# A sixth table on the one-hot matmul path, and a software-pipelined tile loop across the PE, ACT and DVE streams

A Trainium2 kernel in raw Bass, reviewed for correctness before it was run.

## The reference

~~~python
import numpy as np
import jax
import jax.numpy as jnp
def _softmax(x, axis=-1):
    return jax.nn.softmax(x, axis=axis)
def _gelu(x):
    return jax.nn.gelu(x, approximate=True)
def _silu(x):
    return jax.nn.silu(x)
def _sigmoid(x):
    return jax.nn.sigmoid(x)
def _layernorm(x, axis=-1, eps=1e-05):
    m = jnp.mean(x, axis=axis, keepdims=True)
    v = jnp.var(x, axis=axis, keepdims=True)
    return (x - m) / jnp.sqrt(v + eps)
def _scatter_add(tgt, idx, src, axis=0):
    return tgt.at[idx].add(src)
def _segment_sum(src, seg, n):
    return jax.ops.segment_sum(src, seg, n)
kernel_name = 'mk_dlrm_tower_d1_rec_r8_e68ca1'
def setup_inputs(seed: int=0):
    np.random.seed(seed)
    _w = jnp.asarray
    def _rec_inputs():
        import jax
        import jax.numpy as jnp
        _tk = jax.random.key(seed)
        ids = jnp.stack([jax.random.randint(jax.random.fold_in(_tk, 200 + f), (512,), 0, v, jnp.int32) for f, v in enumerate([1250, 12500, 125000, 12500, 1250, 1000, 12500, 12500, 1250, 12500, 1000, 12500, 12500, 1250, 1250, 1250, 1250, 1250, 1250, 1250, 1250, 1250, 1250, 1250, 1250, 12500])], axis=1)
        tbl_0 = 0.05 * jax.random.normal(jax.random.fold_in(_tk, 500 + 0), (1250, 128), jnp.float32)
        tbl_1 = 0.05 * jax.random.normal(jax.random.fold_in(_tk, 500 + 1), (12500, 128), jnp.float32)
        tbl_2 = 0.05 * jax.random.normal(jax.random.fold_in(_tk, 500 + 2), (125000, 128), jnp.float32)
        tbl_3 = 0.05 * jax.random.normal(jax.random.fold_in(_tk, 500 + 3), (12500, 128), jnp.float32)
        tbl_4 = 0.05 * jax.random.normal(jax.random.fold_in(_tk, 500 + 4), (1250, 128), jnp.float32)
        tbl_5 = 0.05 * jax.random.normal(jax.random.fold_in(_tk, 500 + 5), (1000, 128), jnp.float32)
        tbl_6 = 0.05 * jax.random.normal(jax.random.fold_in(_tk, 500 + 6), (12500, 128), jnp.float32)
        tbl_7 = 0.05 * jax.random.normal(jax.random.fold_in(_tk, 500 + 7), (12500, 128), jnp.float32)
        tbl_8 = 0.05 * jax.random.normal(jax.random.fold_in(_tk, 500 + 8), (1250, 128), jnp.float32)
        tbl_9 = 0.05 * jax.random.normal(jax.random.fold_in(_tk, 500 + 9), (12500, 128), jnp.float32)
        tbl_10 = 0.05 * jax.random.normal(jax.random.fold_in(_tk, 500 + 10), (1000, 128), jnp.float32)
        tbl_11 = 0.05 * jax.random.normal(jax.random.fold_in(_tk, 500 + 11), (12500, 128), jnp.float32)
        tbl_12 = 0.05 * jax.random.normal(jax.random.fold_in(_tk, 500 + 12), (12500, 128), jnp.float32)
        tbl_13 = 0.05 * jax.random.normal(jax.random.fold_in(_tk, 500 + 13), (1250, 128), jnp.float32)
        tbl_14 = 0.05 * jax.random.normal(jax.random.fold_in(_tk, 500 + 14), (1250, 128), jnp.float32)
        tbl_15 = 0.05 * jax.random.normal(jax.random.fold_in(_tk, 500 + 15), (1250, 128), jnp.float32)
        tbl_16 = 0.05 * jax.random.normal(jax.random.fold_in(_tk, 500 + 16), (1250, 128), jnp.float32)
        tbl_17 = 0.05 * jax.random.normal(jax.random.fold_in(_tk, 500 + 17), (1250, 128), jnp.float32)
        tbl_18 = 0.05 * jax.random.normal(jax.random.fold_in(_tk, 500 + 18), (1250, 128), jnp.float32)
        tbl_19 = 0.05 * jax.random.normal(jax.random.fold_in(_tk, 500 + 19), (1250, 128), jnp.float32)
        tbl_20 = 0.05 * jax.random.normal(jax.random.fold_in(_tk, 500 + 20), (1250, 128), jnp.float32)
        tbl_21 = 0.05 * jax.random.normal(jax.random.fold_in(_tk, 500 + 21), (1250, 128), jnp.float32)
        tbl_22 = 0.05 * jax.random.normal(jax.random.fold_in(_tk, 500 + 22), (1250, 128), jnp.float32)
        tbl_23 = 0.05 * jax.random.normal(jax.random.fold_in(_tk, 500 + 23), (1250, 128), jnp.float32)
        tbl_24 = 0.05 * jax.random.normal(jax.random.fold_in(_tk, 500 + 24), (1250, 128), jnp.float32)
        tbl_25 = 0.05 * jax.random.normal(jax.random.fold_in(_tk, 500 + 25), (12500, 128), jnp.float32)
        _rk = jax.random.fold_in(_tk, 7)
        r_dense_features = -0.000520686 + 1.00062 * jax.random.normal(jax.random.fold_in(_rk, 101), (512, 128), jnp.float32)
        W_top1 = 0.0405887 * jax.random.normal(jax.random.fold_in(_tk, 801), (607, 512), jnp.float32)
        W_top2 = 0.0441942 * jax.random.normal(jax.random.fold_in(_tk, 802), (512, 256), jnp.float32)
        W_top3 = 0.0625 * jax.random.normal(jax.random.fold_in(_tk, 803), (256, 1), jnp.float32)
        b_top1 = jnp.zeros((512,), jnp.float32)
        b_top2 = jnp.zeros((256,), jnp.float32)
        return (r_dense_features, ids, tbl_0, tbl_1, tbl_2, tbl_3, tbl_4, tbl_5, tbl_6, tbl_7, tbl_8, tbl_9, tbl_10, tbl_11, tbl_12, tbl_13, tbl_14, tbl_15, tbl_16, tbl_17, tbl_18, tbl_19, tbl_20, tbl_21, tbl_22, tbl_23, tbl_24, tbl_25, W_top1, b_top1, W_top2, b_top2, W_top3)
    r_dense_features, ids, tbl_0, tbl_1, tbl_2, tbl_3, tbl_4, tbl_5, tbl_6, tbl_7, tbl_8, tbl_9, tbl_10, tbl_11, tbl_12, tbl_13, tbl_14, tbl_15, tbl_16, tbl_17, tbl_18, tbl_19, tbl_20, tbl_21, tbl_22, tbl_23, tbl_24, tbl_25, W_top1, b_top1, W_top2, b_top2, W_top3 = _rec_inputs()
    def _L0_rec_setup():
        import jax, jax.numpy as jnp
        import numpy as np
        F = 26
        N = F + 1
        _TRIU_I, _TRIU_J = np.triu_indices(N, k=1)
        key = jax.random.key(seed)
        k1, k2 = jax.random.split(key)
        B, D = (2048, 128)
        dense_features = jax.random.normal(k1, (B, D), dtype=jnp.float32)
        sparse_features = jax.random.normal(k2, (B, F, D), dtype=jnp.float32)
        return {'dense_features': dense_features, 'sparse_features': sparse_features}
    _L0_rec_all = _L0_rec_setup()
    _L0_rec_in = {k: v for k, v in _L0_rec_all.items() if k in ()}
    del _L0_rec_all
    return {'r_dense_features': r_dense_features, 'ids': ids, 'tbl_0': tbl_0, 'tbl_1': tbl_1, 'tbl_2': tbl_2, 'tbl_3': tbl_3, 'tbl_4': tbl_4, 'tbl_5': tbl_5, 'tbl_6': tbl_6, 'tbl_7': tbl_7, 'tbl_8': tbl_8, 'tbl_9': tbl_9, 'tbl_10': tbl_10, 'tbl_11': tbl_11, 'tbl_12': tbl_12, 'tbl_13': tbl_13, 'tbl_14': tbl_14, 'tbl_15': tbl_15, 'tbl_16': tbl_16, 'tbl_17': tbl_17, 'tbl_18': tbl_18, 'tbl_19': tbl_19, 'tbl_20': tbl_20, 'tbl_21': tbl_21, 'tbl_22': tbl_22, 'tbl_23': tbl_23, 'tbl_24': tbl_24, 'tbl_25': tbl_25, 'W_top1': W_top1, 'b_top1': b_top1, 'W_top2': W_top2, 'b_top2': b_top2, 'W_top3': W_top3}
def reference(r_dense_features, ids, tbl_0, tbl_1, tbl_2, tbl_3, tbl_4, tbl_5, tbl_6, tbl_7, tbl_8, tbl_9, tbl_10, tbl_11, tbl_12, tbl_13, tbl_14, tbl_15, tbl_16, tbl_17, tbl_18, tbl_19, tbl_20, tbl_21, tbl_22, tbl_23, tbl_24, tbl_25, W_top1, b_top1, W_top2, b_top2, W_top3):
    import jax
    import jax.numpy as jnp
    def _L0_rec_ref(dense_features, sparse_features):
        import jax, jax.numpy as jnp
        import numpy as np
        F = 26
        N = F + 1
        _TRIU_I, _TRIU_J = np.triu_indices(N, k=1)
        combined = jnp.concatenate([dense_features[:, None, :], sparse_features], axis=1)
        interactions = jnp.einsum('bnd,bmd->bnm', combined, combined)
        interactions_flat = interactions[:, _TRIU_I, _TRIU_J]
        return jnp.concatenate([dense_features, interactions_flat], axis=1)
    e = jnp.stack([tbl_0[ids[:, 0]], tbl_1[ids[:, 1]], tbl_2[ids[:, 2]], tbl_3[ids[:, 3]], tbl_4[ids[:, 4]], tbl_5[ids[:, 5]], tbl_6[ids[:, 6]], tbl_7[ids[:, 7]], tbl_8[ids[:, 8]], tbl_9[ids[:, 9]], tbl_10[ids[:, 10]], tbl_11[ids[:, 11]], tbl_12[ids[:, 12]], tbl_13[ids[:, 13]], tbl_14[ids[:, 14]], tbl_15[ids[:, 15]], tbl_16[ids[:, 16]], tbl_17[ids[:, 17]], tbl_18[ids[:, 18]], tbl_19[ids[:, 19]], tbl_20[ids[:, 20]], tbl_21[ids[:, 21]], tbl_22[ids[:, 22]], tbl_23[ids[:, 23]], tbl_24[ids[:, 24]], tbl_25[ids[:, 25]]], axis=1)
    z = _L0_rec_ref(r_dense_features, e)
    z = z.reshape(z.shape[0], -1)
    h = jnp.concatenate([z, r_dense_features], axis=1)
    h = jnp.maximum(h @ W_top1 + b_top1, 0.0)
    h = jnp.maximum(h @ W_top2 + b_top2, 0.0)
    y = h @ W_top3
    return y
_drawn_inputs = setup_inputs
def setup_inputs(seed=0):
    import zlib
    import numpy as np
    out = dict(_drawn_inputs(seed))
    spreads = {'b_top1': (0.0, 0.1), 'b_top2': (0.0, 0.1)}
    factors = {}
    for name, (base, spread) in spreads.items():
        noise = np.random.default_rng([zlib.crc32(name.encode()), seed]).standard_normal(out[name].shape)
        drawn = base * np.exp(spread * noise) if base else spread * noise
        out[name] = jnp.asarray(drawn.astype(out[name].dtype))
    for name, factor in factors.items():
        out[name] = (out[name] * factor).astype(out[name].dtype)
    return out
~~~

## The kernel before

This version passed the check below.

~~~python
import numpy as np
import concourse.bass as bass
from concourse import mybir
from contextlib import ExitStack
FP32 = mybir.dt.float32
FP32R = mybir.dt.float32r
INT32 = mybir.dt.int32
ALU = mybir.AluOpType
ACT = mybir.ActivationFunctionType
P = 128
D = 128
TABLES = 26
FEATS = TABLES + 1
SLOT = 32
BATCH = 512
TILES = BATCH // P
H1, H2 = 512, 256
K2 = H1 // P
HOT_FIRST, HOT = 20, 5
HOT_ROWS = 1250
ROW_BLOCKS = 10
HOT_P = HOT_ROWS // ROW_BLOCKS
HOT_CUT = 112
ONES = 4
GATHERED = [f for f in range(TABLES) if not HOT_FIRST <= f < HOT_FIRST + HOT]
GROUP = 4
MEMBERS = [GATHERED[i:i + GROUP] for i in range(0, len(GATHERED), GROUP)]
GROUPS = len(MEMBERS)
FIRST_HALF = GROUPS // 2
SPLIT = MEMBERS[FIRST_HALF][0]
QUAD = P // SLOT
GRAMS = P // QUAD
PER_BANK = 4
CHUNK_BANKS = 2
CHUNK = PER_BANK * CHUNK_BANKS
CHUNKS = GRAMS // CHUNK
STARS = FEATS - 1
STEPS = -(-STARS // QUAD)
def runs(members):
    out = []
    for i, f in enumerate(members):
        if out and f == out[-1][1] + out[-1][2]:
            out[-1][2] += 1
        else:
            out.append([i, f, 1])
    return out
def build(nc, ids, hot_ids, tables, dense, w1, b1, w2, b2, w3, out):
    ctx = ExitStack()
    with ctx:
        def sb(name, shape, dt=FP32):
            return ctx.enter_context(nc.sbuf_tensor(name, shape, dt))
        def ps(name, shape):
            return ctx.enter_context(nc.psum_tensor(name, shape, FP32))
        def sem(name):
            return ctx.enter_context(nc.semaphore(name))
        ids_half = [sb("ids_first", [P, SPLIT], INT32), sb("ids_second", [P, TABLES - SPLIT], INT32)]
        rows = sb("rows", [P, TABLES, D])
        dense_rows = sb("dense_rows", [P, TILES, D])
        hot_ids_all = sb("hot_ids_all", [HOT_P, HOT, BATCH], INT32)
        hot_rows = sb("hot_rows", [HOT_P, HOT, ROW_BLOCKS, D])
        hot_hi = [sb(f"hot_hi_{i}", [HOT_P, ROW_BLOCKS, D], FP32R) for i in range(2)]
        hot_lo = [sb(f"hot_lo_{i}", [HOT_P, ROW_BLOCKS, D], FP32R) for i in range(2)]
        onehot = [sb(f"onehot_{i}", [HOT_P, BATCH], FP32R) for i in range(ONES)]
        row_no_int = sb("row_no_int", [HOT_P, ROW_BLOCKS], INT32)
        row_no = sb("row_no", [HOT_P, ROW_BLOCKS])
        hotT = sb("hotT", [D, HOT, TILES, P])
        ident = sb("ident", [P, P])
        denseT = sb("denseT", [D, TILES, P])
        denseT_now = sb("denseT_now", [D, P])
        featT = sb("featT", [D, P, SLOT])
        dots = sb("dots", [P, STEPS, P])
        w_dense = sb("w_dense", [P, 2, H1])
        w_dsum = sb("w_dsum", [P, H1])
        w_dots = sb("w_dots", [P, STEPS, H1])
        w_mid = sb("w_mid", [P, K2, H2])
        b1_col = sb("b1_col", [P, K2])
        b2_all = sb("b2_all", [P, H2])
        w3_all = sb("w3_all", [P, H2])
        h1 = sb("h1", [P, H1])
        h1T = sb("h1T", [P, K2, P])
        h2 = sb("h2", [P, H2])
        h2w = sb("h2w", [P, H2])
        y_now = sb("y_now", [P, 1])
        y_all = sb("y_all", [P, TILES])
        turned = [ps("turned_even", [P, GROUP, P]), ps("turned_odd", [P, GROUP, P])]
        gram = [ps("gram_even", [P, CHUNK_BANKS, P * PER_BANK]), ps("gram_odd", [P, CHUNK_BANKS, P * PER_BANK])]
        layer = ps("layer", [P, H1])
        h1_turned = ps("h1_turned", [P, K2, P])
        hot_sum = [layer[:, :], h1_turned[:, :, :].rearrange("p k b -> p (k b)")]
        ids_ready = [sem("ids_ready_first"), sem("ids_ready_second")]
        dense_loaded = sem("dense_loaded")
        gathered = [sem(f"gathered_{j}") for j in range(GROUPS)]
        hot_ids_loaded = [sem(f"hot_ids_loaded_{h}") for h in range(HOT)]
        hot_loaded = [sem(f"hot_loaded_{h}") for h in range(HOT)]
        row_no_made = sem("row_no_made")
        row_no_ready = sem("row_no_ready")
        hi_ready = sem("hi_ready")
        lo_ready = sem("lo_ready")
        onehot_ready = sem("onehot_ready")
        onehot_used = sem("onehot_used")
        hotT_ready = sem("hotT_ready")
        tile_hot = sem("tile_hot")
        ident_zero = sem("ident_zero")
        ident_ready = sem("ident_ready")
        w_zeroed = sem("w_zeroed")
        wd_loaded = sem("wd_loaded")
        wdots_loaded = sem("wdots_loaded")
        wmid_loaded = sem("wmid_loaded")
        small_loaded = sem("small_loaded")
        wsum_ready = sem("wsum_ready")
        dense_turned = sem("dense_turned")
        denseT_ready = sem("denseT_ready")
        tile_dense = sem("tile_dense")
        pads_zeroed = sem("pads_zeroed")
        turned_done = sem("turned_done")
        feat_vec = sem("feat_vec")
        feat_act = sem("feat_act")
        gram_done = sem("gram_done")
        dots_vec = sem("dots_vec")
        dots_act = sem("dots_act")
        l1_done = sem("l1_done")
        h1_ready = sem("h1_ready")
        h1_turned_done = sem("h1_turned_done")
        h1T_ready = sem("h1T_ready")
        l2_done = sem("l2_done")
        h2_ready = sem("h2_ready")
        y_ready = sem("y_ready")
        y_stored = sem("y_stored")
        out_written = sem("out_written")
        ids_tiled = ids.rearrange("(p t) f -> p t f", t=TILES)
        ids_src = [ids_tiled[:, :, 0:SPLIT], ids_tiled[:, :, SPLIT:TABLES]]
        half_groups = [range(0, FIRST_HALF), range(FIRST_HALF, GROUPS)]
        EVENS, ODDS = (GROUPS + 1) // 2, GROUPS // 2
        featT_by_feat = featT[:, :, :].rearrange("d b n -> d n b")
        dots_cols = dots[:, :, :].rearrange("p k (c a b s) -> p s c k a b", s=QUAD, c=CHUNKS, a=CHUNK_BANKS)
        def spread(copy, s, c):
            src = gram[c % 2][SLOT * s:SLOT * (s + 1), :, 0:PER_BANK * QUAD * FEATS].rearrange(
                "n a (b e m) -> n e m a b", b=PER_BANK, e=QUAD)
            for r in range(QUAD):
                ks = len(range(r, STARS, QUAD))
                last = copy(dots_cols[SLOT * r:SLOT * (r + 1), s, c, 0:ks],
                            src[:, s, r:r + QUAD * (ks - 1) + 1:QUAD])
            return last
        block = ctx.enter_context(nc.Block())
        @block.sync
        def _(sp):
            def load_hot(i):
                table = tables[HOT_FIRST + i].rearrange("(p c) d -> p c d", c=ROW_BLOCKS)
                sp.dma_start(hot_ids_all[:, i, :], hot_ids[i:i + 1, :].broadcast_to([HOT_P, BATCH])).then_inc(
                    hot_ids_loaded[i], 16)
                for part in (slice(0, HOT_CUT), slice(HOT_CUT, HOT_P)):
                    sp.dma_start(hot_rows[part, i, :, :], table[part]).then_inc(hot_loaded[i], 16)
            sp.dma_start(ids_half[0][:, :], ids_src[0][:, 0, :]).then_inc(ids_ready[0], 16)
            load_hot(0)
            sp.dma_start(ids_half[1][:, :], ids_src[1][:, 0, :]).then_inc(ids_ready[1], 16)
            sp.dma_start(dense_rows[:, :, :], dense.rearrange("(p t) d -> p t d", t=TILES)).then_inc(dense_loaded, 16)
            for i in range(1, HOT):
                load_hot(i)
            sp.dma_start(w_dense[:, 0, :], w1[0:D, :]).then_inc(wd_loaded, 16)
            sp.dma_start(w_dense[:, 1, :], w1[w1.shape[0] - D:, :]).then_inc(wd_loaded, 16)
            sp.wait_ge(w_zeroed, 1)
            row = D
            for m in range(STARS):
                k, r, n = m // QUAD, m % QUAD, FEATS - 1 - m
                sp.dma_start(w_dots[SLOT * r + m + 1:SLOT * r + FEATS, k, :], w1[row:row + n, :]).then_inc(
                    wdots_loaded, 16)
                row += n
            sp.dma_start(b1_col[:, :], b1.rearrange("(c p o) -> p c o", p=P, o=1),
                         allow_slow_non_contiguous=True).then_inc(small_loaded, 16)
            sp.dma_start(b2_all[:, :], b2.rearrange("(o n) -> o n", o=1).broadcast_to([P, H2])).then_inc(small_loaded, 16)
            sp.dma_start(w3_all[:, :], w3.rearrange("n o -> o n").broadcast_to([P, H2])).then_inc(small_loaded, 16)
            sp.dma_start(w_mid[:, :, :], w2.rearrange("(c p) n -> p c n", p=P)).then_inc(wmid_loaded, 16)
            with sp.Fori(1, TILES) as t:
                for h in range(2):
                    sp.wait_ge(w_zeroed, 1)
                    for j in half_groups[h]:
                        sp.wait_ge(gathered[j], 16 * len(MEMBERS[j]) * t)
                    sp.dma_start(ids_half[h][:, :], ids_src[h][:, bass.ds(t, 1), :]).then_inc(ids_ready[h], 16)
            sp.wait_ge(y_stored, TILES)
            sp.dma_start(out.rearrange("(p t) o -> p (t o)", t=TILES), y_all[:, :]).then_inc(out_written, 16)
            sp.wait_ge(out_written, 16)
        @block.gpsimd
        def _(pool):
            nc.gpsimd.memset(ident[:, :], 0.0).then_inc(ident_zero, 1)
            pool.wait_ge(ident_zero, 1)
            nc.gpsimd.affine_select(out=ident[:, :], in_=ident[:, :], compare_op=ALU.not_equal, fill=1.0, base=0,
                                    pattern=[[-1, P]], channel_multiplier=1).then_inc(ident_ready, 1)
            nc.gpsimd.iota(row_no_int[:, :], pattern=[[1, ROW_BLOCKS]], base=0,
                           channel_multiplier=ROW_BLOCKS).then_inc(row_no_made, 1)
            def gather(j):
                h = int(j >= FIRST_HALF)
                for f in MEMBERS[j]:
                    col = f - h * SPLIT
                    pool.indirect_dma_start(rows[:, f, :], None, tables[f],
                                            bass.IndirectOffsetOnAxis(ap=ids_half[h][:, col:col + 1], axis=0)
                                            ).then_inc(gathered[j], 16)
            for j in range(GROUPS):
                if j in (0, FIRST_HALF):
                    pool.wait_ge(ids_ready[int(j > 0)], 16)
                gather(j)
            with pool.Fori(1, TILES) as t:
                for j in range(GROUPS):
                    read = pool.snap(GROUPS * (t - 1) + j + 1)
                    if j in (0, FIRST_HALF):
                        landed = pool.snap(16 * (t + 1))
                    pool.wait_ge(ident_ready, 1)
                    if j in (0, FIRST_HALF):
                        pool.wait_ge(ids_ready[int(j > 0)], landed)
                    pool.wait_ge(turned_done, read)
                    gather(j)
        @block.tensor
        def _(pe):
            pe.wait_ge(dense_loaded, 16)
            pe.wait_ge(ident_ready, 1)
            for t in range(TILES):
                last = nc.tensor.transpose(turned[0][:, t, :], dense_rows[:, t, :], ident[:, :])
            last.then_inc(dense_turned, 1)
            pe.wait_ge(denseT_ready, 1)
            pe.wait_ge(pads_zeroed, 1)
            def hot(i):
                pe.wait_ge(hi_ready, i + 1)
                pe.wait_ge(lo_ready, i + 1)
                if i >= 2:
                    pe.wait_ge(hotT_ready, i - 1)
                for c in range(ROW_BLOCKS):
                    pe.wait_ge(onehot_ready, ROW_BLOCKS * i + c + 1)
                    ones = onehot[(ROW_BLOCKS * i + c) % ONES][:, :]
                    nc.tensor.matmul(hot_sum[i % 2], hot_hi[i % 2][:, c, :], ones, start=c == 0, stop=False)
                    last = nc.tensor.matmul(hot_sum[i % 2], hot_lo[i % 2][:, c, :], ones, start=False,
                                            stop=c == ROW_BLOCKS - 1)
                    last.then_inc(onehot_used, 1)
            def tile(t, first):
                for j in range(GROUPS):
                    if first and j < HOT:
                        hot(j)
                    pe.wait_ge(gathered[j], 16 * len(MEMBERS[j]) * (t + 1))
                    if j % 2 == 0 and not (first and j == 0):
                        pe.wait_ge(feat_vec, EVENS * t + j // 2)
                    if j % 2 == 1 and not (first and j == 1):
                        pe.wait_ge(feat_act, ODDS * t + j // 2)
                    for i, f in enumerate(MEMBERS[j]):
                        last = nc.tensor.transpose(turned[j % 2][:, i, :], rows[:, f, :], ident[:, :])
                    last.then_inc(turned_done, 1)
                pe.wait_ge(tile_dense, t + 1)
                pe.wait_ge(tile_hot, t + 1)
                pe.wait_ge(feat_vec, EVENS * (t + 1))
                pe.wait_ge(feat_act, ODDS * (t + 1))
                for c in range(CHUNKS):
                    if not (first and c < 2):
                        done = CHUNKS * t + max(c - 1, 0)
                        pe.wait_ge(dots_vec, done)
                        pe.wait_ge(dots_act, done)
                    for a in range(CHUNK_BANKS):
                        for b in range(PER_BANK):
                            g = CHUNK * c + PER_BANK * a + b
                            cols = QUAD * FEATS
                            last = nc.tensor.matmul(
                                gram[c % 2][:, a, cols * b:cols * (b + 1)].rearrange("p (s n) -> p s n", s=QUAD),
                                featT[:, QUAD * g:QUAD * (g + 1), :], featT[:, QUAD * g:QUAD * (g + 1), 0:FEATS], start=True, stop=True)
                    last.then_inc(gram_done, 1)
                if first:
                    pe.wait_ge(wsum_ready, 1)
                    pe.wait_ge(wdots_loaded, 16 * STARS)
                    pe.wait_ge(wmid_loaded, 16)
                nc.tensor.matmul(layer[:, :], denseT_now[:, :], w_dsum[:, :], start=True, stop=False)
                pe.wait_ge(dots_vec, CHUNKS * (t + 1))
                pe.wait_ge(dots_act, CHUNKS * (t + 1))
                for k in range(STEPS):
                    kp = SLOT * len(range(QUAD * k, min(QUAD * (k + 1), STARS)))
                    last = nc.tensor.matmul(layer[:, :], dots[0:kp, k, :], w_dots[0:kp, k, :], start=False,
                                            stop=k == STEPS - 1)
                last.then_inc(l1_done, 1)
                pe.wait_ge(h1_ready, t + 1)
                for k in range(K2):
                    last = nc.tensor.transpose(h1_turned[:, k, :], h1[:, P * k:P * (k + 1)], ident[:, :])
                last.then_inc(h1_turned_done, 1)
                pe.wait_ge(h1T_ready, t + 1)
                for k in range(K2):
                    last = nc.tensor.matmul(layer[:, 0:H2], h1T[:, k, :], w_mid[:, k, :], start=k == 0,
                                            stop=k == K2 - 1)
                last.then_inc(l2_done, 1)
            tile(0, True)
            with pe.Fori(1, TILES) as t:
                tile(t, False)
        @block.scalar
        def _(act):
            def hot_part(i):
                act.wait_ge(hot_loaded[i], 32)
                if i >= 2:
                    act.wait_ge(onehot_used, ROW_BLOCKS * (i - 1))
                nc.scalar.copy(hot_hi[i % 2][:, :, :], hot_rows[:, i, :, :]).then_inc(hi_ready, 1)
                if i >= 1:
                    hot_out(i - 1)
            def hot_out(i):
                act.wait_ge(onehot_used, ROW_BLOCKS * (i + 1))
                nc.scalar.copy(hotT[:, i, :, :].rearrange("d t b -> d (t b)"), hot_sum[i % 2]).then_inc(hotT_ready, 1)
            def tile(t, first):
                if not first:
                    act.wait_ge(gram_done, CHUNKS * t)
                else:
                    hot_part(0)
                    act.wait_ge(pads_zeroed, 1)
                for j in range(GROUPS):
                    if first and j + 1 < HOT:
                        hot_part(j + 1)
                    if j % 2 == 0:
                        continue
                    act.wait_ge(turned_done, GROUPS * t + j + 1)
                    for i, f, n in runs(MEMBERS[j]):
                        last = nc.scalar.copy(featT_by_feat[:, 1 + f:1 + f + n], turned[1][:, i:i + n, :])
                    last.then_inc(feat_act, 1)
                if first:
                    hot_out(HOT - 1)
                    act.wait_ge(hotT_ready, HOT)
                nc.scalar.copy(featT_by_feat[:, 1 + HOT_FIRST:1 + HOT_FIRST + HOT],
                               hotT[:, :, bass.ds(t, 1), :].rearrange("d i t b -> d i (t b)")).then_inc(tile_hot, 1)
                if not first:
                    act.wait_ge(l1_done, t)
                for c in range(CHUNKS):
                    act.wait_ge(gram_done, CHUNKS * t + c + 1)
                    spread(nc.scalar.copy, 2, c)
                    spread(nc.scalar.copy, 3, c).then_inc(dots_act, 1)
                if first:
                    act.wait_ge(small_loaded, 16 * 3)
                act.wait_ge(h1_turned_done, t + 1)
                if not first:
                    act.wait_ge(l2_done, t)
                for k in range(K2):
                    last = nc.scalar.activation(h1T[:, k, :], h1_turned[:, k, :], ACT.Relu, bias=b1_col[:, k:k + 1])
                last.then_inc(h1T_ready, 1)
            tile(0, True)
            with act.Fori(1, TILES) as t:
                tile(t, False)
        @block.vector
        def _(dve):
            dve.wait_ge(row_no_made, 1)
            nc.vector.tensor_copy(row_no[:, :], row_no_int[:, :]).then_inc(row_no_ready, 1)
            dve.wait_ge(row_no_ready, 1)
            nc.vector.memset(w_dots[:, :, :], 0.0).then_inc(w_zeroed, 1)
            nc.vector.memset(featT[:, :, FEATS:SLOT], 0.0).then_inc(pads_zeroed, 1)
            dve.wait_ge(dense_turned, 1)
            nc.vector.tensor_copy(denseT[:, :, :], turned[0][:, :, :]).then_inc(denseT_ready, 1)
            dve.wait_ge(denseT_ready, 1)
            def hot_onehot(i):
                dve.wait_ge(hi_ready, i + 1)
                if i >= 2:
                    dve.wait_ge(onehot_used, ROW_BLOCKS * (i - 1))
                nc.vector.tensor_sub(hot_lo[i % 2][:, :, :], hot_rows[:, i, :, :],
                                     hot_hi[i % 2][:, :, :].bitcast(FP32)).then_inc(lo_ready, 1)
                dve.wait_ge(hot_ids_loaded[i], 16)
                for c in range(ROW_BLOCKS):
                    n = ROW_BLOCKS * i + c
                    if n >= ONES:
                        dve.wait_ge(onehot_used, n - ONES + 1)
                    nc.vector.tensor_scalar(onehot[n % ONES][:, :], hot_ids_all[:, i, :], row_no[:, c:c + 1], None,
                                            op0=ALU.is_equal).then_inc(onehot_ready, 1)
            def tile(t, first):
                if not first:
                    dve.wait_ge(gram_done, CHUNKS * t)
                if not first:
                    dve.wait_ge(l1_done, t)
                nc.vector.tensor_copy(denseT_now[:, :], denseT[:, bass.ds(t, 1), :].rearrange("d t b -> d (t b)"))
                nc.vector.tensor_copy(featT[:, :, 0], denseT[:, bass.ds(t, 1), :].rearrange("d t b -> d (t b)")
                                      ).then_inc(tile_dense, 1)
                for j in range(GROUPS):
                    if first and j < HOT:
                        hot_onehot(j)
                    if j % 2 == 1:
                        continue
                    dve.wait_ge(turned_done, GROUPS * t + j + 1)
                    for i, f, n in runs(MEMBERS[j]):
                        last = nc.vector.tensor_copy(featT_by_feat[:, 1 + f:1 + f + n], turned[0][:, i:i + n, :])
                    last.then_inc(feat_vec, 1)
                if first:
                    dve.wait_ge(wd_loaded, 32)
                    nc.vector.tensor_add(w_dsum[:, :], w_dense[:, 0, :], w_dense[:, 1, :]).then_inc(wsum_ready, 1)
                for c in range(CHUNKS):
                    dve.wait_ge(gram_done, CHUNKS * t + c + 1)
                    spread(nc.vector.tensor_copy, 0, c)
                    spread(nc.vector.tensor_copy, 1, c).then_inc(dots_vec, 1)
                dve.wait_ge(l1_done, t + 1)
                nc.vector.tensor_copy(h1[:, :], layer[:, :]).then_inc(h1_ready, 1)
                dve.wait_ge(l2_done, t + 1)
                if first:
                    dve.wait_ge(small_loaded, 16 * 3)
                nc.vector.tensor_add(h2[:, :], layer[:, 0:H2], b2_all[:, :]).then_inc(h2_ready, 1)
                dve.wait_ge(h2_ready, t + 1)
                nc.vector.scalar_tensor_tensor(h2w[:, :], h2[:, :], 0.0, w3_all[:, :], op0=ALU.max, op1=ALU.mult,
                                               accum_out=y_now[:, :]).then_inc(y_ready, 1)
                dve.wait_ge(y_ready, t + 1)
                nc.vector.tensor_copy(y_all[:, bass.ds(t, 1)], y_now[:, :]).then_inc(y_stored, 1)
            tile(0, True)
            with dve.Fori(1, TILES) as t:
                tile(t, False)
def kernel(**inputs):
    import concourse.bacc as bacc
    from concourse.bass_utils import run_bass_kernel_spmd
    nc = bacc.Bacc("TRN2", target_bir_lowering=False, num_devices=1)
    arrays = {}
    def given(name):
        a = np.ascontiguousarray(inputs[name])
        arrays[f"in_{name}"] = a
        return nc.dram_tensor(f"in_{name}", a.shape, mybir.dt.from_np(a.dtype), kind="ExternalInput").ap()
    ids = given("ids")
    hot = np.asarray(inputs["ids"])[:, HOT_FIRST:HOT_FIRST + HOT].reshape(P, TILES, HOT).transpose(2, 1, 0)
    arrays["in_hot_ids"] = np.ascontiguousarray(hot).reshape(HOT, BATCH)
    hot_ids = nc.dram_tensor("in_hot_ids", (HOT, BATCH), mybir.dt.from_np(arrays["in_hot_ids"].dtype),
                             kind="ExternalInput").ap()
    tables = [given(f"tbl_{f}") for f in range(TABLES)]
    dense, w1, b1, w2, b2, w3 = (given(n) for n in ("r_dense_features", "W_top1", "b_top1", "W_top2", "b_top2",
                                                    "W_top3"))
    out = nc.dram_tensor("out", (BATCH, 1), FP32, kind="ExternalOutput").ap()
    build(nc, ids, hot_ids, tables, dense, w1, b1, w2, b2, w3, out)
    return run_bass_kernel_spmd(nc, [arrays], core_ids=[0]).results[0]["out"]
~~~

## The change

Table 19 moves from the gathered set to the tables read by one-hot matmuls. That leaves 20 gathered tables in five full groups of four, so one transpose group and one gather per tile disappear. The three compute streams are rewritten as small stage functions. In the loop, the MLP of tile `t - 1` runs between the transposes and feature copies of tile `t`, and the last tile's MLP is drained after the loop. In the prologue the first one-hot table starts before the dense transposes, and the one-hot builds are split around the feature copies.

~~~diff
--- before.py
+++ after.py
@@ -15,9 +15,9 @@
 BATCH = 512
 TILES = BATCH // P
 H1, H2 = 512, 256
 K2 = H1 // P
-HOT_FIRST, HOT = 20, 5
+HOT_FIRST, HOT = 19, 6
 HOT_ROWS = 1250
 ROW_BLOCKS = 10
 HOT_P = HOT_ROWS // ROW_BLOCKS
 HOT_CUT = 112
@@ -209,39 +209,30 @@
                     pool.wait_ge(turned_done, read)
                     gather(j)
         @block.tensor
         def _(pe):
-            pe.wait_ge(dense_loaded, 16)
-            pe.wait_ge(ident_ready, 1)
-            for t in range(TILES):
-                last = nc.tensor.transpose(turned[0][:, t, :], dense_rows[:, t, :], ident[:, :])
-            last.then_inc(dense_turned, 1)
-            pe.wait_ge(denseT_ready, 1)
-            pe.wait_ge(pads_zeroed, 1)
             def hot(i):
                 pe.wait_ge(hi_ready, i + 1)
                 pe.wait_ge(lo_ready, i + 1)
                 if i >= 2:
                     pe.wait_ge(hotT_ready, i - 1)
                 for c in range(ROW_BLOCKS):
-                    pe.wait_ge(onehot_ready, ROW_BLOCKS * i + c + 1)
-                    ones = onehot[(ROW_BLOCKS * i + c) % ONES][:, :]
-                    nc.tensor.matmul(hot_sum[i % 2], hot_hi[i % 2][:, c, :], ones, start=c == 0, stop=False)
-                    last = nc.tensor.matmul(hot_sum[i % 2], hot_lo[i % 2][:, c, :], ones, start=False,
-                                            stop=c == ROW_BLOCKS - 1)
-                    last.then_inc(onehot_used, 1)
-            def tile(t, first):
-                for j in range(GROUPS):
-                    if first and j < HOT:
-                        hot(j)
-                    pe.wait_ge(gathered[j], 16 * len(MEMBERS[j]) * (t + 1))
-                    if j % 2 == 0 and not (first and j == 0):
-                        pe.wait_ge(feat_vec, EVENS * t + j // 2)
-                    if j % 2 == 1 and not (first and j == 1):
-                        pe.wait_ge(feat_act, ODDS * t + j // 2)
-                    for i, f in enumerate(MEMBERS[j]):
-                        last = nc.tensor.transpose(turned[j % 2][:, i, :], rows[:, f, :], ident[:, :])
-                    last.then_inc(turned_done, 1)
+                    n = ROW_BLOCKS * i + c
+                    pe.wait_ge(onehot_ready, n + 1)
+                    nc.tensor.matmul(hot_sum[i % 2], hot_hi[i % 2][:, c, :], onehot[n % ONES][:, :], start=c == 0,
+                                     stop=False)
+                    nc.tensor.matmul(hot_sum[i % 2], hot_lo[i % 2][:, c, :], onehot[n % ONES][:, :], start=False,
+                                     stop=c == ROW_BLOCKS - 1).then_inc(onehot_used, 1)
+            def turn(t, j):
+                pe.wait_ge(gathered[j], 16 * len(MEMBERS[j]) * (t + 1))
+                if j % 2 == 0 and not (isinstance(t, int) and j == 0):
+                    pe.wait_ge(feat_vec, EVENS * t + j // 2)
+                if j % 2 == 1 and not (isinstance(t, int) and j == 1):
+                    pe.wait_ge(feat_act, ODDS * t + j // 2)
+                for i, f in enumerate(MEMBERS[j]):
+                    last = nc.tensor.transpose(turned[j % 2][:, i, :], rows[:, f, :], ident[:, :])
+                last.then_inc(turned_done, 1)
+            def dot(t, first=False):
                 pe.wait_ge(tile_dense, t + 1)
                 pe.wait_ge(tile_hot, t + 1)
                 pe.wait_ge(feat_vec, EVENS * (t + 1))
                 pe.wait_ge(feat_act, ODDS * (t + 1))
@@ -251,148 +242,203 @@
                         pe.wait_ge(dots_vec, done)
                         pe.wait_ge(dots_act, done)
                     for a in range(CHUNK_BANKS):
                         for b in range(PER_BANK):
-                            g = CHUNK * c + PER_BANK * a + b
+                            at = QUAD * (CHUNK * c + PER_BANK * a + b)
                             cols = QUAD * FEATS
                             last = nc.tensor.matmul(
                                 gram[c % 2][:, a, cols * b:cols * (b + 1)].rearrange("p (s n) -> p s n", s=QUAD),
-                                featT[:, QUAD * g:QUAD * (g + 1), :], featT[:, QUAD * g:QUAD * (g + 1), 0:FEATS], start=True, stop=True)
+                                featT[:, at:at + QUAD, :], featT[:, at:at + QUAD, 0:FEATS], start=True, stop=True)
                     last.then_inc(gram_done, 1)
-                if first:
-                    pe.wait_ge(wsum_ready, 1)
-                    pe.wait_ge(wdots_loaded, 16 * STARS)
-                    pe.wait_ge(wmid_loaded, 16)
+            def first_layer_dense(t):
+                pe.wait_ge(tile_dense, t + 1)
                 nc.tensor.matmul(layer[:, :], denseT_now[:, :], w_dsum[:, :], start=True, stop=False)
-                pe.wait_ge(dots_vec, CHUNKS * (t + 1))
-                pe.wait_ge(dots_act, CHUNKS * (t + 1))
-                for k in range(STEPS):
-                    kp = SLOT * len(range(QUAD * k, min(QUAD * (k + 1), STARS)))
-                    last = nc.tensor.matmul(layer[:, :], dots[0:kp, k, :], w_dots[0:kp, k, :], start=False,
-                                            stop=k == STEPS - 1)
-                last.then_inc(l1_done, 1)
+            def first_layer_dots(k):
+                kp = SLOT * len(range(QUAD * k, min(QUAD * (k + 1), STARS)))
+                last = nc.tensor.matmul(layer[:, :], dots[0:kp, k, :], w_dots[0:kp, k, :], start=False,
+                                        stop=k == STEPS - 1)
+                if k == STEPS - 1:
+                    last.then_inc(l1_done, 1)
+            def turn_h1(t):
                 pe.wait_ge(h1_ready, t + 1)
                 for k in range(K2):
                     last = nc.tensor.transpose(h1_turned[:, k, :], h1[:, P * k:P * (k + 1)], ident[:, :])
                 last.then_inc(h1_turned_done, 1)
+            def second_layer(t):
                 pe.wait_ge(h1T_ready, t + 1)
                 for k in range(K2):
                     last = nc.tensor.matmul(layer[:, 0:H2], h1T[:, k, :], w_mid[:, k, :], start=k == 0,
                                             stop=k == K2 - 1)
                 last.then_inc(l2_done, 1)
-            tile(0, True)
+            pe.wait_ge(ident_ready, 1)
+            hot(0)
+            pe.wait_ge(dense_loaded, 16)
+            for t in range(TILES):
+                last = nc.tensor.transpose(turned[0][:, t, :], dense_rows[:, t, :], ident[:, :])
+            last.then_inc(dense_turned, 1)
+            pe.wait_ge(denseT_ready, 1)
+            for j in range(GROUPS):
+                turn(0, j)
+                if j + 1 < HOT:
+                    hot(j + 1)
+            dot(0, first=True)
+            pe.wait_ge(wsum_ready, 1)
+            pe.wait_ge(wdots_loaded, 16 * STARS)
+            pe.wait_ge(wmid_loaded, 16)
             with pe.Fori(1, TILES) as t:
-                tile(t, False)
+                turn(t, 0)
+                first_layer_dense(t - 1)
+                turn(t, 1)
+                pe.wait_ge(dots_vec, CHUNKS * t)
+                pe.wait_ge(dots_act, CHUNKS * t)
+                for k in range(STEPS):
+                    first_layer_dots(k)
+                    if k == 2:
+                        turn(t, 2)
+                turn(t, 3)
+                turn_h1(t - 1)
+                for j in range(4, GROUPS - 1):
+                    turn(t, j)
+                second_layer(t - 1)
+                turn(t, GROUPS - 1)
+                dot(t)
+            first_layer_dense(TILES - 1)
+            pe.wait_ge(dots_vec, CHUNKS * TILES)
+            pe.wait_ge(dots_act, CHUNKS * TILES)
+            for k in range(STEPS):
+                first_layer_dots(k)
+            turn_h1(TILES - 1)
+            second_layer(TILES - 1)
         @block.scalar
         def _(act):
-            def hot_part(i):
+            def hot_upper(i):
                 act.wait_ge(hot_loaded[i], 32)
                 if i >= 2:
                     act.wait_ge(onehot_used, ROW_BLOCKS * (i - 1))
                 nc.scalar.copy(hot_hi[i % 2][:, :, :], hot_rows[:, i, :, :]).then_inc(hi_ready, 1)
-                if i >= 1:
-                    hot_out(i - 1)
             def hot_out(i):
                 act.wait_ge(onehot_used, ROW_BLOCKS * (i + 1))
                 nc.scalar.copy(hotT[:, i, :, :].rearrange("d t b -> d (t b)"), hot_sum[i % 2]).then_inc(hotT_ready, 1)
-            def tile(t, first):
-                if not first:
-                    act.wait_ge(gram_done, CHUNKS * t)
-                else:
-                    hot_part(0)
-                    act.wait_ge(pads_zeroed, 1)
-                for j in range(GROUPS):
-                    if first and j + 1 < HOT:
-                        hot_part(j + 1)
-                    if j % 2 == 0:
-                        continue
-                    act.wait_ge(turned_done, GROUPS * t + j + 1)
-                    for i, f, n in runs(MEMBERS[j]):
-                        last = nc.scalar.copy(featT_by_feat[:, 1 + f:1 + f + n], turned[1][:, i:i + n, :])
-                    last.then_inc(feat_act, 1)
-                if first:
-                    hot_out(HOT - 1)
-                    act.wait_ge(hotT_ready, HOT)
+            def feats(t, j):
+                act.wait_ge(turned_done, GROUPS * t + j + 1)
+                for i, f, n in runs(MEMBERS[j]):
+                    last = nc.scalar.copy(featT_by_feat[:, 1 + f:1 + f + n], turned[1][:, i:i + n, :])
+                last.then_inc(feat_act, 1)
+            def feats_hot(t):
                 nc.scalar.copy(featT_by_feat[:, 1 + HOT_FIRST:1 + HOT_FIRST + HOT],
                                hotT[:, :, bass.ds(t, 1), :].rearrange("d i t b -> d i (t b)")).then_inc(tile_hot, 1)
-                if not first:
-                    act.wait_ge(l1_done, t)
+            def spreads(t):
                 for c in range(CHUNKS):
                     act.wait_ge(gram_done, CHUNKS * t + c + 1)
                     spread(nc.scalar.copy, 2, c)
                     spread(nc.scalar.copy, 3, c).then_inc(dots_act, 1)
-                if first:
-                    act.wait_ge(small_loaded, 16 * 3)
+            def h1_relu(t):
                 act.wait_ge(h1_turned_done, t + 1)
-                if not first:
-                    act.wait_ge(l2_done, t)
                 for k in range(K2):
                     last = nc.scalar.activation(h1T[:, k, :], h1_turned[:, k, :], ACT.Relu, bias=b1_col[:, k:k + 1])
                 last.then_inc(h1T_ready, 1)
-            tile(0, True)
+            hot_upper(0)
+            for j in range(max(GROUPS, HOT)):
+                if j + 1 < HOT:
+                    hot_upper(j + 1)
+                if j < HOT:
+                    hot_out(j)
+                if j % 2 == 1 and j < GROUPS:
+                    feats(0, j)
+            act.wait_ge(hotT_ready, HOT)
+            feats_hot(0)
+            spreads(0)
+            act.wait_ge(small_loaded, 16 * 3)
             with act.Fori(1, TILES) as t:
-                tile(t, False)
+                act.wait_ge(gram_done, CHUNKS * t)
+                feats_hot(t)
+                feats(t, 1)
+                feats(t, 3)
+                h1_relu(t - 1)
+                for j in range(5, GROUPS, 2):
+                    feats(t, j)
+                act.wait_ge(l1_done, t)
+                spreads(t)
+            h1_relu(TILES - 1)
         @block.vector
         def _(dve):
-            dve.wait_ge(row_no_made, 1)
-            nc.vector.tensor_copy(row_no[:, :], row_no_int[:, :]).then_inc(row_no_ready, 1)
-            dve.wait_ge(row_no_ready, 1)
-            nc.vector.memset(w_dots[:, :, :], 0.0).then_inc(w_zeroed, 1)
-            nc.vector.memset(featT[:, :, FEATS:SLOT], 0.0).then_inc(pads_zeroed, 1)
-            dve.wait_ge(dense_turned, 1)
-            nc.vector.tensor_copy(denseT[:, :, :], turned[0][:, :, :]).then_inc(denseT_ready, 1)
-            dve.wait_ge(denseT_ready, 1)
-            def hot_onehot(i):
+            def hot_lower(i):
                 dve.wait_ge(hi_ready, i + 1)
                 if i >= 2:
                     dve.wait_ge(onehot_used, ROW_BLOCKS * (i - 1))
                 nc.vector.tensor_sub(hot_lo[i % 2][:, :, :], hot_rows[:, i, :, :],
                                      hot_hi[i % 2][:, :, :].bitcast(FP32)).then_inc(lo_ready, 1)
+            def hot_onehots(i, blocks):
                 dve.wait_ge(hot_ids_loaded[i], 16)
-                for c in range(ROW_BLOCKS):
+                for c in blocks:
                     n = ROW_BLOCKS * i + c
                     if n >= ONES:
                         dve.wait_ge(onehot_used, n - ONES + 1)
                     nc.vector.tensor_scalar(onehot[n % ONES][:, :], hot_ids_all[:, i, :], row_no[:, c:c + 1], None,
                                             op0=ALU.is_equal).then_inc(onehot_ready, 1)
-            def tile(t, first):
-                if not first:
-                    dve.wait_ge(gram_done, CHUNKS * t)
-                if not first:
-                    dve.wait_ge(l1_done, t)
-                nc.vector.tensor_copy(denseT_now[:, :], denseT[:, bass.ds(t, 1), :].rearrange("d t b -> d (t b)"))
-                nc.vector.tensor_copy(featT[:, :, 0], denseT[:, bass.ds(t, 1), :].rearrange("d t b -> d (t b)")
-                                      ).then_inc(tile_dense, 1)
-                for j in range(GROUPS):
-                    if first and j < HOT:
-                        hot_onehot(j)
-                    if j % 2 == 1:
-                        continue
-                    dve.wait_ge(turned_done, GROUPS * t + j + 1)
-                    for i, f, n in runs(MEMBERS[j]):
-                        last = nc.vector.tensor_copy(featT_by_feat[:, 1 + f:1 + f + n], turned[0][:, i:i + n, :])
-                    last.then_inc(feat_vec, 1)
-                if first:
-                    dve.wait_ge(wd_loaded, 32)
-                    nc.vector.tensor_add(w_dsum[:, :], w_dense[:, 0, :], w_dense[:, 1, :]).then_inc(wsum_ready, 1)
+            def dense_now(t, out):
+                return nc.vector.tensor_copy(out, denseT[:, bass.ds(t, 1), :].rearrange("d t b -> d (t b)"))
+            def feats(t, j):
+                dve.wait_ge(turned_done, GROUPS * t + j + 1)
+                for i, f, n in runs(MEMBERS[j]):
+                    last = nc.vector.tensor_copy(featT_by_feat[:, 1 + f:1 + f + n], turned[0][:, i:i + n, :])
+                last.then_inc(feat_vec, 1)
+            def spreads(t):
                 for c in range(CHUNKS):
                     dve.wait_ge(gram_done, CHUNKS * t + c + 1)
                     spread(nc.vector.tensor_copy, 0, c)
                     spread(nc.vector.tensor_copy, 1, c).then_inc(dots_vec, 1)
+            def h1_copy(t):
                 dve.wait_ge(l1_done, t + 1)
                 nc.vector.tensor_copy(h1[:, :], layer[:, :]).then_inc(h1_ready, 1)
+            def last_layer(t):
                 dve.wait_ge(l2_done, t + 1)
-                if first:
-                    dve.wait_ge(small_loaded, 16 * 3)
                 nc.vector.tensor_add(h2[:, :], layer[:, 0:H2], b2_all[:, :]).then_inc(h2_ready, 1)
                 dve.wait_ge(h2_ready, t + 1)
                 nc.vector.scalar_tensor_tensor(h2w[:, :], h2[:, :], 0.0, w3_all[:, :], op0=ALU.max, op1=ALU.mult,
                                                accum_out=y_now[:, :]).then_inc(y_ready, 1)
                 dve.wait_ge(y_ready, t + 1)
                 nc.vector.tensor_copy(y_all[:, bass.ds(t, 1)], y_now[:, :]).then_inc(y_stored, 1)
-            tile(0, True)
+            nc.vector.memset(w_dots[:, :, :], 0.0).then_inc(w_zeroed, 1)
+            nc.vector.memset(featT[:, :, FEATS:SLOT], 0.0).then_inc(pads_zeroed, 1)
+            dve.wait_ge(row_no_made, 1)
+            nc.vector.tensor_copy(row_no[:, :], row_no_int[:, :]).then_inc(row_no_ready, 1)
+            dve.wait_ge(row_no_ready, 1)
+            hot_lower(0)
+            hot_onehots(0, range(ROW_BLOCKS))
+            dve.wait_ge(dense_turned, 1)
+            nc.vector.tensor_copy(denseT[:, :, :], turned[0][:, :, :]).then_inc(denseT_ready, 1)
+            dve.wait_ge(denseT_ready, 1)
+            dense_now(0, denseT_now[:, :])
+            dense_now(0, featT[:, :, 0]).then_inc(tile_dense, 1)
+            for j in range(max(GROUPS, HOT)):
+                if j + 1 < HOT:
+                    hot_lower(j + 1)
+                    hot_onehots(j + 1, range(0, ONES))
+                if j % 2 == 0 and j < GROUPS:
+                    feats(0, j)
+                if j + 1 < HOT:
+                    hot_onehots(j + 1, range(ONES, ROW_BLOCKS))
+            dve.wait_ge(wd_loaded, 32)
+            nc.vector.tensor_add(w_dsum[:, :], w_dense[:, 0, :], w_dense[:, 1, :]).then_inc(wsum_ready, 1)
+            dve.wait_ge(small_loaded, 16 * 3)
+            spreads(0)
             with dve.Fori(1, TILES) as t:
-                tile(t, False)
+                dve.wait_ge(gram_done, CHUNKS * t)
+                feats(t, 0)
+                feats(t, 2)
+                h1_copy(t - 1)
+                dense_now(t, denseT_now[:, :])
+                dense_now(t, featT[:, :, 0]).then_inc(tile_dense, 1)
+                evens = list(range(4, GROUPS, 2))
+                for j in evens[:-1] if GROUPS % 2 else evens:
+                    feats(t, j)
+                last_layer(t - 1)
+                if GROUPS % 2:
+                    feats(t, GROUPS - 1)
+                spreads(t)
+            h1_copy(TILES - 1)
+            last_layer(TILES - 1)
 def kernel(**inputs):
     import concourse.bacc as bacc
     from concourse.bass_utils import run_bass_kernel_spmd
     nc = bacc.Bacc("TRN2", target_bir_lowering=False, num_devices=1)
~~~

## The check

The check is the build for the chip, then a run in the instruction-level simulator with its race detector on. The run must end, and the outputs must be finite and agree with the reference within bounds. The ways it can end:

A. it passes
B. a data race: two accesses to the same memory (SBUF, PSUM or DRAM) that nothing orders, a PSUM bank conflict among them
C. a semaphore race: a wait that different increments can meet, or an increment or clear that is not ordered with a wait and can change what the wait sees
D. deadlock or hang: instructions wait on each other for ever, whether the build finds the cycle, the simulator stops, or the run times out
E. NaN or inf turns up in an output or on the way
F. wrong values: finite, but they differ from the reference by more than the check allows
G. a read of memory that was never written or still holds another tile's data, or an access out of bounds
H. the build refuses the kernel: no space, an operand or instruction that the hardware rules do not allow, or a check of the builder such as low-precision accumulation
I. the chip stops the program with an error

## The review, before the run

**Constants.** `GATHERED` is 0–18 and 25, so there are 20 tables and `GROUPS` = 5. `SPLIT` = 8, `EVENS` = 3 and `ODDS` = 2. Table 19 has 1250 rows, which matches `HOT_ROWS`. The last group `[16,17,18,25]` gives runs (0,16,3) and (3,25,1). `featT` columns are then 0, 1–19, 20–25 (hot), 26 and the pads 27–31, so every column is written. The new buffers bring SBUF to about 155 KB per partition. PSUM stays at eight banks.

**Prologue.** PE runs `hot(0)`, the dense transposes, then `turn(0,j)` and `hot(j+1)` for j = 0..4, which covers all six hot tables.
- ACT's loop over `max(GROUPS, HOT)` = 6 does `hot_out(0..5)`. `hot_out(5)` needs `onehot_used` 60, which `hot(5)` delivers.
- DVE builds four one-hots ahead. Block n = 10i+3 needs `onehot_used` 10i, all from the previous table, so DVE reaches `feats(0,j)` without needing a PE step that lies beyond it.
- `hot(i)` waits `hotT_ready` i-1, meaning `hot_out(i-2)` has drained that bank. No cycle was found.

**Dropped `pads_zeroed` waits.** The memset precedes the DVE copy that raises `denseT_ready`. PE waits for that before any `turn`, and ACT's `feats` follow `turned_done`. `dot` also waits `tile_dense`. The pads are ordered.

**Loop counts, trip t = 1..3.** `turned_done` rises 5t+1..5t+5 in the order 0,1,2,3,4, since `range(4, GROUPS - 1)` is empty. The pool's `GROUPS * (t - 1) + j + 1` matches this.
- `feat_vec` gains 3 per tile (groups 0, 2, 4) and `feat_act` gains 2 (groups 1, 3).
- PE order: turn 0, dense, turn 1, dots with turn 2 inside, `l1_done`, turn 3, `turn_h1`, `second_layer`, turn 4, `dot`.
- DVE order: feats 0, 2, `h1_copy`, dense, `last_layer`, feats 4, spreads.
- ACT order: hot, feats 1, 3, `h1_relu`, spreads.
- Each wait is met by an earlier step of the other engines.
- `y_stored` is 3 in the loop plus 1 after it, which equals `TILES`.

**`layer` bank: the place that deserves the least trust.** `first_layer_dense(t - 1)` overwrites it with no wait on `last_layer(t - 2)`.
- In trip t-1, DVE runs `last_layer(t-2)` before `feats(t-1, 4)`. PE's `dot(t-1)` waits `feat_vec` ≥ 3t, which only that copy completes. The overwrite is ordered.
- At t = 1 the earlier reader is `hot_out(4)`, ordered by `tile_hot`.
- `second_layer` overwrites only after `h1_ready`.
- The accumulation group is held open across `turn(t,1)` and `turn(t,2)`, which write other banks.

**`h1T` without the `l2_done` wait.** `h1_relu(t-1)` waits `h1_turned_done` ≥ t. That increment is on PE transposes issued after `second_layer(t-2)`, so in-order completion covers its reads. The passing version already relied on this with `last.then_inc` over several transposes. `h1_turned` is free once PE has waited `h1T_ready`.

**Other reuse.**
- `denseT_now` for t is written after `h1_copy(t-1)` has waited `l1_done` ≥ t.
- `dots` for t is written after `l1_done` ≥ t: DVE through `h1_copy`, ACT by its own wait.
- `featT` is protected by `gram_done` ≥ 4t on both engines.
- `gram` chunks are protected by `dots_vec` and `dots_act`.
- `h1` is rewritten after `l1_done` ≥ t+1, which follows `turn_h1(t-1)` on PE.
- DVE and ACT read different quadrants of `gram`, as before.

**Semaphores.** Compute semaphores keep one producing engine. `gathered[j]` waits are always for the full 64(t+1), and the next gather follows `turned_done`.

**Build.** `bass.ds(t - 1, 1)` on `y_all` is a new kind of offset. The pool loop already builds expressions from `t - 1`, and the range 0..2 is in bounds.

**Numerics.** The hi/lo float32r split is unchanged and is applied to one more table. The host-side `hot` slice follows the constants.

Chances: A 84, B 5, C 2, D 3, E 1, F 2, G 1, H 2, I 0.

Forecast: A

## The result

The version passed the check.

## Why

The single run passed. It does not test any line left out, so the orders below come from the code; each slip named is not run.

**Constants.** Moving table 19 leaves 20 gathered tables: `GROUPS` 5, `EVENS` 3, `ODDS` 2, `SPLIT` 8. Table 25 reads column 17 of the 18-column second half. The hot block writes `featT` columns 20–25 and the last group writes 17–19 and 26, so no column is left unwritten.

**Six hot tables against five groups.** ACT and DVE loop over `range(max(GROUPS, HOT))`. PE runs `hot(0)` first and then `hot(j + 1)` for j = 0..4, which reaches table 5 exactly. Had ACT looped over `range(GROUPS)`, `hot_out(5)` would be missing. `hotT_ready` would stop at 5, and `act.wait_ge(hotT_ready, HOT)` would wait for ever.

**The `layer` bank.** `first_layer_dense(t - 1)` opens the bank with no wait on DVE's last reader, `last_layer(t - 2)`. Two waits inside `dot(t - 1)`, one trip earlier, order them.
- `pe.wait_ge(feat_vec, EVENS * (t + 1))` needs the copy of group 4, which DVE issues after `last_layer`.
- The wait before chunk 2 needs a `dots_vec` increment from `spreads`, which also follows `last_layer`.

If `last_layer` stood after `spreads(t)`, neither would cover it, and PE's write could meet DVE's read in one bank. The hot sums share the two MLP banks. `hot_out(4)` and `hot_out(5)` are drained before `feats_hot(0)` raises `tile_hot`, which `dot(0)` awaits.

**The open accumulation.** `turn(t, 1)` and `turn(t, 2)` run between the dense matmul and the last dots matmul. They write `turned`, whose two tiles fill one bank each. The declared PSUM tiles add up to eight banks, so `layer` keeps its bits. A `turned` tile in `layer`'s bank could have let a transpose clear them.

**`h1T` without the `l2_done` wait.** ACT starts trip t with `act.wait_ge(gram_done, CHUNKS * t)`. Those grams are issued on PE after `second_layer(t - 2)`, and `h1_turned_done` comes later still. The reads of the old `h1T` are therefore past before `h1_relu(t - 1)` writes.

**`denseT_now` and `dots`.** DVE writes both for tile t only after `h1_copy(t - 1)` has waited for `l1_done` ≥ t. ACT has its own `act.wait_ge(l1_done, t)` before `spreads(t)`. Had `dense_now(t, denseT_now[:, :])` come before `feats(t, 2)`, it could overwrite the operand of the previous tile's dense matmul, which PE issues between `turn(t, 0)` and `turn(t, 2)`.

**No cycle in the loop.** PE's `turn(t, 2)` needs `feats(t, 0)`, and `turn(t, 3)` needs ACT's `feats(t, 1)`. `turn_h1` needs `h1_copy`, `second_layer` needs `h1_relu`, and `turn(t, 4)` needs `feats(t, 2)`. Each holder has, by that point, only waits that PE has already met.

The evidence does not settle how close the outputs are to the bound, or whether the new order is faster.

## On a chip

The pass leaves timing open, along with order that rests on engine behaviour: `h1T` reuse and `last.then_inc` over several transposes need PE to finish in program order, which the Trainium skill's "TensorE: Matmul & The Clock Gate" states. ACT and DVE may read `gram` at the same moment, in different 32-partition quadrants; the skill's "PSUM — Partial Sum Buffer" reports that as clean. No chip run is shown for this kernel.

## The review in hindsight

The review was right. The step that decided it was finding that the missing wait on `layer` is supplied one trip earlier: `last_layer` precedes the copy of group 4 on DVE, and `dot` waits for that copy.

It left some points thinner than the code allows. It missed the second guard on `layer`: the chunk-2 wait in `dot` needs a spread that follows `last_layer`. That guard would hold even if `GROUPS` were even and the late copy vanished.

It named `hot_out(4)` for `layer` but not `hot_out(5)` for the `h1_turned` bank, although the same `tile_hot` wait covers both.

It did not look at `isinstance(t, int)` in `turn`, which replaced the `first` flag. If the loop's `t` were a Python int, `turn` would skip the waits on `feat_vec` and `feat_act` for groups 0 and 1 in every trip.

"Each wait is met by an earlier step of the other engines" is correct for the waits between engines (DVE meets `h2_ready` and `y_ready` itself), but the walk behind it is not written out.

## What to carry to other kernels

When a loop is software-pipelined and explicit waits disappear, look for the last reader of each reused buffer and then for a later step of that same engine that the writer already waits on, possibly a trip earlier. Check too that the read is known to be complete when that later step signals: DMAs issued from one engine, for example, need not complete in order. When a constant moves work between two loops, check every range that assumed one count was the larger. When other matmuls or transposes run inside an open accumulation group, check which PSUM banks and quadrants they write: on trn2 the Trainium skill's "PSUM — Partial Sum Buffer" says that one group's `first_mm` clearing another group's bits gives wrong numbers without an error.
